# A change to a kernel

A Trainium2 kernel in raw Bass. Each change is traced through the code before it is run; then its result is given, and at the end why.

## The inputs

From the reference program:

~~~python
kernel_name = 'mk_xattn_ffn_d2_seqx_r4_c7b9ee'
~~~

The reference program's inputs, by name, type and shape:

~~~text
x: float32 [8, 256, 512]
ctx_2048: float32 [8, 256, 512]
L0_xattn_ssm_kernel: float32 [32, 512]
L0_xattn_D: float32 [32]
L0_ffn_router_w: float32 [512, 16]
L0_ffn_router_b: float32 [16]
L0_ffn_expert_w: float32 [512, 512]
L0_ffn_expert_b: float32 [512]
L1_xattn_Wh: float32 [4, 128, 128]
L1_xattn_wg_w: float32 [512, 512]
L1_xattn_wo_w: float32 [512, 512]
L1_xattn_gn_gamma: float32 [512]
L1_xattn_gn_beta: float32 [512]
L1_ffn_Wg: float32 [1408, 512]
L1_ffn_Wu: float32 [1408, 512]
L1_ffn_Wd: float32 [512, 1408]
L1_ffn_Wr: float32 [8, 512]
L1_ffn_Ag: float32 [8, 16, 512]
L1_ffn_Bg: float32 [8, 1408, 16]
L1_ffn_Au: float32 [8, 16, 512]
L1_ffn_Bu: float32 [8, 1408, 16]
L1_ffn_Ad: float32 [8, 16, 1408]
L1_ffn_Bd: float32 [8, 512, 16]
~~~

## The kernel

This version passes the check below. Parts that the changes do not touch are left out, as marked.

~~~python
from contextlib import ExitStack
import concourse.bass as bass
from concourse import mybir
F32 = mybir.dt.float32
F32R = mybir.dt.float32r
I32 = mybir.dt.int32
ALU = mybir.AluOpType
ACT = mybir.ActivationFunctionType
X_AXIS = mybir.AxisListType.X
P = 128
BATCH, SEQ, DIM = 8, 256, 512
TOKENS = BATCH * SEQ
TILES = TOKENS // P
KB = DIM // P
GROUP = 4
GROUPS = TILES // GROUP
GTOK = GROUP * P
EPS = 1e-5
GN_EPS = 1e-3
HEADS, HD = 32, 8
# ... lines 21 to 23 left out
EXPERTS = 16
CAPACITY = TOKENS // EXPERTS
BITS = 30
STEPS = BITS // 2
BIT_STEPS = 4
RHEADS = DIM // P
FE, RANK = 8, 16
DFF = 1408
CHUNKS = DFF // P
# ... lines 33 to 36 left out
def build(nc, x, ctx_in, taps, d_heads, consts, bits, rw, rb, ew, eb, wh, decay, wg, wo, gb,
# ... lines 38 to 48 left out
    with stack:
        start_of, primed = {}, []
        def sem(name, start=0):
            s = stack.enter_context(nc.semaphore(name))
            if start:
                start_of[s.name] = start
                primed.append((s, start))
            return s
        def sems(name, n, start=0):
            return [sem(f"{name}{i}", start) for i in range(n)]
        banks = stack.enter_context(nc.psum_tensor("banks", [P, 8, 512], F32))
        BASE = 16512
        CT_AT = BASE + 43008
        QT_AT, XH_AT, XL_AT, W_AT = (CT_AT + i * 32768 for i in (1, 2, 3, 4))
        def place(spot, *buffers):
            made = []
            for name, shape, dt in buffers:
                t = nc.alloc_sbuf_tensor_at(name, shape, dt, offset=spot)
                n = 4
                for s in shape[1:]:
                    n *= s
                spot += -(-n // 32) * 32
                made.append(t)
            assert spot <= BASE + 212832
            return made
        xres, cst, mhalf, stat6, mom, vare, rstd, nmr, gate = place(
# ... lines 75 to 77 left out
        xn, = place(BASE + 34816, ("xn", [P, GROUP, DIM], F32))
# ... lines 79 to 94 left out
        lg, st_, junk, eqs, scan, onesr, lsc, cnt, pre, met, over, vs = place(
            W_AT + 17408, ("lg", [P, TILES * EXPERTS], F32), ("st_", [P, 2 * P], F32), ("junk", [P, 3, 2 * P], F32),
            ("eqs", [P, 2 * P], F32), ("scan", [P, 2 * P], F32), ("onesr", [P, P], F32), ("lsc", [P, 2 * TILES], F32),
            ("cnt", [P, 8], F32), ("pre", [P, 8], I32), ("met", [P, 4], F32), ("over", [P, 1], F32),
            ("vs", [P, 16], F32))
# ... lines 100 to 103 left out
        ye, = place(XH_AT, ("ye", [P, KB * TOKENS], F32))
        xt, = place(XL_AT, ("xt", [P, KB * TOKENS], F32))
        ret, = place(XH_AT, ("ret", [P, TILES, DIM], F32))
        vh, vl, cch, ccl, whh, whl, grh, grl = place(
            QT_AT, ("vh", [P, TILES, P], F32R), ("vl", [P, TILES, P], F32R), ("cch", [P, 2, GTOK], F32R),
            ("ccl", [P, 2, GTOK], F32R), ("whh", [P, RHEADS, P], F32R), ("whl", [P, RHEADS, P], F32R),
            ("grh", [P, RHEADS, P], F32R), ("grl", [P, RHEADS, P], F32R))
        wht, = place(QT_AT, ("wht", [P, RHEADS, P], F32))
        mth, mtl, aw, ah, al, dmask, xxh, xxl = place(
# ... lines 113 to 125 stand in the diff
        lwf, = place(W_AT + 32256, ("lwf", [P, LW], F32))
        lwl, = place(W_AT + 32256, ("lwl", [P, LW], F32R))
        frc, = place(W_AT, ("frc", [P, KB, 2 * FE], F32R))
        ra0, = place(LW_AT + 4 * KB * FE, ("ra0", [P, 2, GTOK], F32))
        ra1, = place(W_AT + 32256 + 4 * KB * FE, ("ra1", [P, 2, GTOK], F32))
        xf, = place(XH_AT, ("xf", [P, GROUPS, 2, KB, GTOK], F32R))
        rhl, = place(XH_AT, ("rhl", [P, 2, 2, 4, GTOK], F32R))
        wst, guh, dnh, hf, silu, zf, zh, zl = place(
            CT_AT, ("wst", [P, 2, GU_W + DN_W], F32), ("guh", [P, 2, GU_W], F32R), ("dnh", [P, 2, DN_W], F32R),
# ... lines 135 to 141 left out
        rs2, rs1 = place(W_AT + 9216, ("rs2", [P, 2, GTOK], F32), ("rs1", [P, 2, GTOK], F32))
        spr, = place(CT_AT + 64512, ("spr", [2 * FE, 2 * P], F32))
        hot2, = place(W_AT + 1024 + 4096, ("hot2", [2 * FE, GTOK], F32))
        rs0, = place(W_AT + 19456, ("rs0", [P, 2, GTOK], F32))
        rt, rsm, rt8 = place(BASE + 34816, ("rt", [P, 6, TILES * FE], F32), ("rsm", [P, 5, TILES], F32),
                             ("rt8", [P, TILES * 4 * FE], F32))
        mk, = place(BASE + 34816, ("mk", [P, 4, GTOK], F32))
        r_made = (rs0, rs1, rs2, ra0)
# ... lines 150 to 155 stand in the diff
            return ap.rearrange("p (k n) -> p k n", k=KB)
        def turned_group(t, g):
            return t[:, :].rearrange("p (k n) -> p k n", k=KB)[:, :, bass.ts(g, GTOK)]
# ... lines 159 to 161 left out
            n = t.shape[2]
            return bass.AP(t[:, :, :].tensor, u * n + offset, [[t.shape[1] * n, P]] + dims)
# ... lines 164 to 170 stand in the diff
        kern_in, kern_ready, toep_written = sem("kern_in"), sem("kern_ready"), sem("toep_written")
        strip_in = sems("strip_in", 3)
# ... lines 173 to 176 left out
        o_turned, x_summed, pair_stats, pair_var, pair_pow, pair_rstd = (
            sem(n) for n in ("o_turned", "x_summed", "pair_stats", "pair_var", "pair_pow", "pair_rstd"))
        xn_ready, xn_turned, xth_ready, xtl_ready = (sem(n) for n in ("xn_ready", "xn_turned", "xth_ready", "xtl_ready"))
# ... lines 180 to 187 left out
        grh_ready, grl_ready, cch_ready, ccl_ready, xxh_ready, xxl_ready = (
            sem(n) for n in ("grh_ready", "grl_ready", "cch_ready", "ccl_ready", "xxh_ready", "xxl_ready"))
        m_done = sem("m_done")
        mv_done, sc_done = sems("mv_done", 2, 1), sems("sc_done", 2, 1)
        mth_ready, vh_ready = sem("mth_ready"), sem("vh_ready")
        mtl_ready, vl_ready = sems("mtl_ready", 2, 1), sems("vl_ready", 2, 1)
# ... lines 194 to 203 stand in the diff
            sem(n) for n in ("xfh_ready", "xfl_ready", "lf_out", "lf_copied", "lf_tok"))
        ra_done, ra_copied, r_vec, r_exp = (sem(n) for n in ("ra_done", "ra_copied", "r_vec", "r_exp"))
# ... lines 206 to 215 left out
        def raised(s):
            return start_of.get(s.name, 0)
        def hold(eng, s, value):
            eng.wait_ge(s, raised(s) + value)
            eng.sem_inc(passed, 1)
        def ln_stats(dve, st, g, src, ready, eps, wait=True):
            s = ln[st]
            dve.wait_ge(s["xn"], raised(s["xn"]) + GROUP * g)
            dve.sem_inc(passed, 1)
            for j in range(GROUP):
                ready(j)
                i = dve.bn_stats(stat6[:, j, :], src(j))
            i.then_inc(s["stats"], 1)
            dve.wait_ge(s["stats"], 2 * g + 1)
            dve.sem_inc(passed, 1)
            for j in range(GROUP):
                i = dve.bn_aggr(mom[:, j, :], stat6[:, j, :])
            i.then_inc(s["stats"], 1)
            dve.wait_ge(s["stats"], 2 * g + 2)
            dve.tensor_scalar(vare[:, 0, :], mom[:, :, 1], eps, None, ALU.add).then_inc(s["var"], 1)
            if wait:
                dve.wait_ge(s["rstd"], g + 1)
        def ln_apply(dve, st, j, src):
            dve.tensor_scalar(xn[:, j, :], src, mom[:, j, 0:1], rstd[:, j:j + 1],
                              ALU.subtract, ALU.mult).then_inc(ln[st]["xn"], 1)
# ... lines 241 to 243 left out
                pool.tensor_tensor(rstd[:, :], vare[:, 0, :], mhalf[:, :], ALU.pow).then_inc(ln[st]["rstd"], 1)
        def turn(pe, bank, src, signal):
            for k in range(KB):
                i = pe.transpose(banks[:, bank, k * P:(k + 1) * P], src[:, k, :], ident)
            i.then_inc(signal, 1)
        def product(pe, dst, wh_, wl_, mh_, ml_, first, last, check=False):
            pe.matmul(dst, wh_, mh_, start=first, stop=False, skip_group_check=check)
            pe.matmul(dst, wh_, ml_, start=False, stop=False, skip_group_check=check)
            return pe.matmul(dst, wl_, mh_, start=False, stop=last, skip_group_check=check)
        def after(eng, ends):
            for s, v in ends:
                eng.wait_ge(s, raised(s) + v)
        def heads(eng, start, first, second, weigh):
            start()
            for h in range(RHEADS - 1):
                second(h)
                first(h + 1)
                weigh(h)
            second(RHEADS - 1)
            weigh(RHEADS - 1)
        END_A = [(ct_copied, TILES), (qt_copied, TILES), (xa_turned, TILES)]
        END_CONV = [(conv_out, HEADS)]
# ... lines 266 to 285 stand in the diff
        def is_chunk(c, k):
            return isinstance(c, int) and c == k
        block = stack.enter_context(nc.Block())
        @block.sync
        def _(sp):
# ... lines 291 to 293 left out
            for g in range(GROUPS):
                for j in range(GROUP):
                    sp.wait_ge(c_in[j], raised(c_in[j]) + 16 * g)
                    sp.sem_inc(passed, 1)
                    sp.wait_ge(ctx_turned, raised(ctx_turned) + GROUP * g + j + 1 - GROUP)
                    sp.sem_inc(passed, 1)
                    sp.dma_start(cin[:, j, :], cr[GROUP * g + j]).then_inc(c_in[j], 16)
                if g == 0:
                    sp.wait_ge(kern_ready, 1)
                    sp.dma_start(bass.AP(toep, 0, [[P + DIM, HEADS], [1, P + DIM]]), kern[:, :]).then_inc(toep_written, 16)
# ... lines 304 to 308 left out
            for h in range(3, HEADS):
                sp.wait_ge(conv_done, h - 2)
                sp.dma_start(strip[:, h % 3, :], strip_of(h)).then_inc(strip_in[h % 3], 16)
                if h == 16:
# ... lines 313 to 330 stand in the diff
                sp.wait_ge(xfl_ready, GROUP * g + GROUP)
                if g == 0:
                    sp.dma_start(spr[:, :], spread).then_inc(lw_in, 16)
# ... lines 334 to 369 left out
            def out_rows(i):
                for j in range(GROUP):
                    sp.wait_ge(xo_ready, raised(xo_ready) + GROUP * i + j + 1)
                    sp.dma_start(outr[GROUP * ORDER[i] + j], xres[:, GROUP * ORDER[i] + j, :]).then_inc(out_written, 16)
# ... lines 374 to 378 left out
        def _(pool):
# ... lines 380 to 419 left out
            def pair_root(n):
                s = slice(2 * (n % 2), 2 * (n % 2) + 2)
                pool.wait_ge(pair_var, n + 1)
                pool.tensor_tensor(rstd[:, s], vare[:, 0, s], mhalf[:, s], ALU.pow).then_inc(pair_pow, 1)
                pool.wait_ge(pair_pow, n + 1)
                pool.tensor_tensor(nmr[:, s], vare[:, 1, s], rstd[:, s], ALU.mult).then_inc(pair_rstd, 1)
            def low(h, q):
                pool.wait_ge(cch_ready, 4 * h + q + 1)
                pool.tensor_tensor(ccl[:, q % 2, :], ct[:, bass.ds(h * TOKENS + q * GTOK, GTOK)],
                                   f(cch[:, q % 2, :]), ALU.subtract).then_inc(ccl_ready, 1)
            for n in range(TILES // 2):
                pair_root(n)
            pool.wait_ge(whh_ready, 1)
            pool.tensor_tensor(whl[:, :, :], whf[:, :, :], f(whh[:, :, :]), ALU.subtract).then_inc(whl_ready, 1)
            low(0, 0)
            low(0, 1)
            for n in range(TILES // 2, TILES):
# ... lines 437 to 469 stand in the diff
                pool.tensor_tensor(gul[:, u, :], wst[:, u, 0:GU_W], f(guh[:, u, :]), ALU.subtract).then_inc(gul_ready, 1)
            def slot(i, c, u, half):
                n = CHUNKS * i + c
                pool.wait_ge(dnh_ready, n + 1)
                pool.tensor_tensor(dnl[:, u, :], wst[:, u, GU_W:], f(dnh[:, u, :]), ALU.subtract).then_inc(dnl_ready, 1)
# ... lines 475 to 485 left out
        def _(act):
# ... lines 487 to 512 left out
            def spread(h):
# ... lines 514 to 518 left out
                rows = y[:, :, 0:4 * HD].rearrange("p m (d i) -> p m d i", d=4)
# ... lines 520 to 525 left out
            for h in range(HEADS):
# ... lines 527 to 531 left out
                if h == 5:
                    act.wait_ge(wB_in, 80)
                    act.activation(ewh[:, :, :], ewf[:, :, :], ACT.Copy)
                    act.activation(ebx[0:64, :], ebb[0:64, :], ACT.Copy)
                    act.activation(rwc[:, :, 0:EXPERTS], rwf[:, :, :], ACT.Copy).then_inc(wB_high, 1)
            after(act, END_CONV)
            def apply(n):
                act.wait_ge(pair_rstd, n + 1)
                for i in (2 * n, 2 * n + 1):
# ... lines 541 to 547 stand in the diff
                act.activation(turned(xth, t), split(banks[:, 4 + t % 2, :]), ACT.Copy).then_inc(xth_ready, 1)
            def logits_out(g):
                act.wait_ge(lgt_out, g + 1)
                act.activation(lgt[:, g % 2, :], banks[0:2 * EXPERTS, 2, :], ACT.Copy).then_inc(lgt_copied, 1)
            def expert_out(t):
                act.wait_ge(yw_done, t + 1)
                act.activation(turned(ye, t), split(banks[:, 6 + t % 2, :]), ACT.Copy).then_inc(yw_copied, 1)
# ... lines 555 to 585 left out
            def high_x(h, q):
                high(xxh, xt, sc_done, h, q).then_inc(xxh_ready, 1)
# ... lines 588 to 596 left out
            def start():
                left = list(range(IN_SEARCH, TILES))
                for n in range(TILES // 2):
                    apply(TILES // 2 + n)
                    if left:
                        expert_out(left.pop(0))
                    keep_turned(2 * n)
                    keep_turned(2 * n + 1)
                    if n == 6:
                        evac_m(0, 0)
                    if n == 7:
                        evac_m(0, 1)
                act.wait_ge(xt_copied, TILES)
                high_x(0, 0)
                high_x(0, 1)
            def first(h):
# ... lines 613 to 617 left out
                act.activation(ah[:, :], aw[:, :], ACT.Copy).then_inc(ah_ready, 1)
                evac_m(h, 0)
                evac_m(h, 1)
            def second(h):
# ... lines 622 to 625 left out
                high_x(h, 2)
                evac_m(h, 2)
                high_x(h, 3)
# ... lines 629 to 684 stand in the diff
                act.wait_ge(lf_out, g + 1)
                act.activation(lgf[:, g % 2, :], banks[0:2 * FE, 6, :], ACT.Copy).then_inc(lf_copied, 1)
# ... lines 687 to 716 stand in the diff
            keep_a(1, 0)
            high_f(14)
# ... lines 719 to 725 left out
            def high_r(i):
                if i == 0:
                    act.wait_ge(xf_spilled, 32)
                for q in range(2):
                    act.wait_ge(rf_ready, 2 * i + q + 1)
                    act.activation(rhl[:, i % 2, 0, q:4:2, :], rf[:, q:4:2, :], ACT.Copy).then_inc(rh_ready, 1)
# ... lines 732 to 756 left out
        def _(pe):
# ... lines 758 to 885 left out
            def project(h, q):
# ... lines 887 to 894 left out
                for i in range(4):
                    a, b = i * P, (i + 1) * P
                    mm = product(pe, banks[:, 2 + u, a:b], cch[:, u, a:b], ccl[:, u, a:b],
                                 whh[:, h, :], whl[:, h, :], True, True)
                mm.then_inc(mv_done[u], 1)
            def scores(h, q):
# ... lines 901 to 907 left out
                for b in range(2):
                    o = b * SEQ
                    first, last = q == 0 and b == 0, q == 3 and b == 1
                    product(pe, banks[:, 4, 0:SEQ], mth[:, u, o:o + P], mtl[:, u, o:o + P],
                            xxh[:, u, o:o + SEQ], xxl[:, u, o:o + SEQ], first, last)
                    mm = product(pe, banks[:, 5, 0:SEQ], mth[:, u, o + P:o + SEQ], mtl[:, u, o + P:o + SEQ],
                                 xxh[:, u, o:o + SEQ], xxl[:, u, o:o + SEQ], first, last)
                mm.then_inc(sc_done[u], 1)
            def start():
                for n in range(TILES // 2):
                    expert_parts((5, 4, 4, 4, KB * TILES)[n] if n < 5 else 0)
                    if n == 5:
                        project(0, 0)
                    if n == 6:
                        project(0, 1)
                    turn_c(2 * n)
                    turn_c(2 * n + 1)
            def first(h):
                project(h, 0)
                project(h, 1)
            def second(h):
# ... lines 929 to 934 left out
            def weigh(h):
                pe.wait_ge(al_ready, raised(al_ready) + h + 1)
                pe.wait_ge(vl_ready[0], raised(vl_ready[0]) + 2 * h + 2)
                pe.wait_ge(vl_ready[1], raised(vl_ready[1]) + 2 * h + 2)
                pe.wait_ge(ro_vec, raised(ro_vec) + 2 * h)
                for o, bank in enumerate((6, 5, 4, 6)):
                    half, i = o // 2, o % 2
                    if o == 3:
                        pe.wait_ge(ro_act, raised(ro_act) + 2 * h + 1)
                    for t in range(2):
                        a = t * SEQ + half * P
                        mm = product(pe, banks[:, bank, :].rearrange("p (b e) -> p b e", b=4), ah[:, a:a + P], al[:, a:a + P],
# ... lines 947 to 989 stand in the diff
                if g == 0:
                    pe.wait_ge(lwl_ready, 2)
                else:
                    pe.wait_ge(lf_copied, g)
                for k in range(KB):
                    for half in range(2):
                        mm = pe.matmul(banks[0:2 * FE, 6, :], frc[:, k, :], xf[:, g, half, k, :],
                                       start=k == 0 and half == 0, stop=k == KB - 1 and half == 1)
                mm.then_inc(lf_out, 1)
            def by_token_f(g):
                pe.wait_ge(lf_copied, g + 1)
                for j in range(GROUP):
                    a = (GROUP * g + j) * FE
                    mm = pe.matmul(banks[:, 7, a:a + FE], lgf[:, g % 2, j * P:(j + 1) * P], both8, start=True, stop=True)
                mm.then_inc(lf_tok, 1)
            def lora_a(g, side, first=0, end=KB):
# ... lines 1006 to 1012 stand in the diff
                    mm = product(pe, banks[:, bank, :], lwh[:, o + k * P:o + (k + 1) * P], lwl[:, o + k * P:o + (k + 1) * P],
                                 xf[:, g, 0, k, :], xf[:, g, 1, k, :], k == 0, k == KB - 1)
                if end == KB:
                    mm.then_inc(ra_done, 1)
# ... lines 1017 to 1043 left out
            for j in range(GROUP):
                at = (GROUP * ORDER[0] + j) * 4 * FE
                mm = pe.transpose(banks[0:2 * FE, 5, j * P:(j + 1) * P], rt8[:, at:at + 2 * FE], ident)
            mm.then_inc(hot_turned, 1)
            for g in range(GROUPS):
                mm = pe.transpose(banks[:, 4, g * P:(g + 1) * P], rt8[:, g * P:(g + 1) * P], ident)
# ... lines 1050 to 1056 stand in the diff
            def base(i, c, u):
                n = CHUNKS * i + c
# ... lines 1059 to 1062 left out
                for bank, o in ((6, 0), (7, DIM)):
# ... lines 1064 to 1067 left out
                    for k in range(KB):
                        a, b = o + k * P, o + (k + 1) * P
                        mm = product(pe, banks[:, bank, :], guh[:, u, a:b], gul[:, u, a:b],
# ... lines 1071 to 1082 left out
            def down(i, c, u, part):
                n = CHUNKS * i + c
                first, last = is_chunk(c, 0), is_chunk(c, CHUNKS - 1)
# ... lines 1086 to 1101 left out
                for s in (1, 2):
                    pe.wait_ge(hl_ready[s], raised(hl_ready[s]) + n + 1)
                    mm = product(pe, banks[:, 3 + s, :], dnh[:, u, DIM:], dnl[:, u, DIM:],
# ... lines 1105 to 1133 left out
        def _(dve):
# ... lines 1135 to 1148 left out
            for h in range(HEADS):
                u = h % 2
                y = banks[:, 4 * u:4 * u + 4, :].rearrange("p l (b c) -> p (l b) c", b=BATCH)
                rows = y[:, :, 0:4 * HD].rearrange("p m (d i) -> p m d i", d=4)
# ... lines 1153 to 1163 left out
                dve.tensor_reduce(head_cols(qt, h), view(pr, u, 0, [[HD * HD, MB], [HD, HD], [1, HD]]),
                                  X_AXIS, ALU.add).then_inc(conv_out, 1)
            after(dve, END_CONV)
            def add_conv(t):
                dve.wait_ge(o_turned, t + 1)
                dve.tensor_tensor(xres[:, t, :], xres[:, t, :], banks[:, t % 2, :], ALU.add).then_inc(x_summed, 1)
            def pair(n):
                s = 2 * (n % 2)
                if n >= 2:
                    dve.wait_ge(xn_ready, 2 * n - 2)
# ... lines 1174 to 1182 stand in the diff
                    i = dve.bn_aggr(mom[:, s + j, :], stat6[:, s + j, :])
# ... lines 1184 to 1190 stand in the diff
                    .then_inc(xtl_ready, 1)
            add_conv(0)
            add_conv(1)
            for n in range(TILES // 2):
                pair(n)
                if n == 0:
                    dve.wait_ge(wB_high, 1)
                    dve.tensor_tensor(ebx[32:64, :], ebb[32:64, :], f(ebx[32:64, :]), ALU.subtract).then_inc(wB_ready, 1)
# ... lines 1199 to 1332 left out
            def start():
                gated_sum(0)
                gated_sum(1)
                for n in range(TILES // 2):
                    pair(TILES // 2 + n)
                    if n < TILES // 2 - 1:
                        gated_sum(2 * n + 2)
                        gated_sum(2 * n + 3)
                low_m(0, 0)
                low_m(0, 1)
                low_x(0, 0)
                low_x(0, 1)
                dve.wait_ge(decay_in, 16)
            def first(h):
# ... lines 1347 to 1352 left out
            def second(h):
# ... lines 1354 to 1361 left out
            def weigh(h):
                if h == RHEADS - 1:
                    floor(h)
                    low_a(h)
                for half, bank in ((0, 5), (1, 6)):
                    dve.wait_ge(ao_done, raised(ao_done) + 4 * h + 2 * half + 2)
                    dve.sem_inc(passed, 1)
                    dve.tensor_copy(batches(ret_out)[:, 4:8, half, bass.ts(h, P)],
# ... lines 1370 to 1412 stand in the diff
                cols = slice(j * P, (j + 1) * P)
                dve.wait_ge(xfh_ready, t + 1)
                dve.tensor_tensor(xf[:, g, 1, :, cols], split(banks[:, 4 + t % 2, :]), f(xf[:, g, 0, :, cols]), ALU.subtract)\
                    .then_inc(xfl_ready, 1)
            def cut_gu(n, half, u):
# ... lines 1418 to 1426 stand in the diff
                low_f(t)
                if t == TILES - 3:
# ... lines 1429 to 1566 left out
    low = 1 << _np.arange(BITS - 2, -1, -2)
# ... lines 1568 to 1609 left out
~~~

## The check

Each version is built for the chip and then run in the instruction-level simulator with its race detector on. The run must end, and the outputs must be finite and agree with the reference within bounds. A version can fail by a data race, a semaphore race, a deadlock, NaN or inf, wrong values, a read of memory that it has not written, or a refusal by the build. The simulator fills memory that was never written with NaN and refuses most reads of bytes that still belong to an earlier tile.

## Change 1, to the kernel above

~~~diff
--- before.py
+++ after.py
@@ -113,13 +113,20 @@
             W_AT + 1024, ("mth", [P, 2, GTOK], F32R), ("mtl", [P, 2, GTOK], F32R), ("aw", [P, 2 * SEQ], F32),
             ("ah", [P, 2 * SEQ], F32R), ("al", [P, 2 * SEQ], F32R), ("dmask", [P, RHEADS, 2 * SEQ], F32),
             ("xxh", [P, 2, GTOK], F32R), ("xxl", [P, 2, GTOK], F32R))
-        wgf, wof, wgh, wgl, woh, wol, xeh, xel = place(
-            CT_AT, ("wgf", [P, KB, DIM], F32), ("wof", [P, KB, DIM], F32), ("wgh", [P, KB, DIM], F32R),
-            ("wgl", [P, KB, DIM], F32R), ("woh", [P, KB, DIM], F32R), ("wol", [P, KB, DIM], F32R),
-            ("xeh", [P, KB, GTOK], F32R), ("xel", [P, KB, GTOK], F32R))
+        wgf, = place(CT_AT, ("wgf", [P, KB, DIM], F32))
+        wgh, wgl = place(CT_AT + 8192, ("wgh", [P, KB, DIM], F32R), ("wgl", [P, KB, DIM], F32R))
+        wr0, = place(CT_AT, ("wr0", [P, KB, GTOK], F32))
+        wr1, woh, wol, xe1, xe2 = place(
+            CT_AT + 24576, ("wr1", [P, KB, GTOK], F32), ("woh", [P, KB, DIM], F32R), ("wol", [P, KB, DIM], F32R),
+            ("xe1", [P, KB, GTOK], F32R), ("xe2", [P, KB, GTOK], F32R))
+        xe0, = place(BASE + 34816, ("xe0", [P, KB, GTOK], F32R))
+        wof, = place(W_AT + 1024, ("wof", [P, KB, DIM], F32))
         zt, uh, ul, gbc = place(
             W_AT + 1024, ("zt", [P, KB, GTOK], F32), ("uh", [P, KB, GTOK], F32R), ("ul", [P, KB, GTOK], F32R),
             ("gbc", [P, 2 * KB], F32))
+        xtr, = place(XL_AT, ("xtr", [P, KB * TOKENS], F32R))
+        wk, xe = (wr0, wr1), (xe0, xe1, xe2, xe1)
+        W_BANKS = ((0, 1, 2, 3),) + 3 * ((7, 5, 4, 6),)
         LW = KB * FE + 2 * DIM + DIM
         LW_AT = W_AT + 25632
         lwh, = place(LW_AT, ("lwh", [P, LW], F32R))
@@ -150,6 +157,10 @@
         r_used = (rs2, ra0, ra1, ra0)
         def f(ap):
             return ap.bitcast(F32)
+        def xel(g, k):
+            return xtr[:, k * TOKENS + g * GTOK:k * TOKENS + (g + 1) * GTOK]
+        def xt_part(g, k):
+            return xt[:, k * TOKENS + g * GTOK:k * TOKENS + (g + 1) * GTOK]
         def turned(t, tile):
             return t[:, :].rearrange("p (k n) -> p k n", k=KB)[:, :, bass.ts(tile, P)]
         def split(ap):
@@ -164,7 +175,7 @@
         s_const = sem("const_in")
         s_set, pick_set = sem("small_set"), sem("pick_set")
         passed = sem("passed")
-        ln = {st: {k: sem(f"{st}_{k}", 1 if k == "xn" else 0) for k in ("stats", "var", "rstd", "xn")} for st in "AE"}
+        ln = {st: {k: sem(f"{st}_{k}", 1 if k == "xn" else 0) for k in ("stats", "var", "rstd", "xn")} for st in "A"}
         x_in, c_in = sems("x_in", 4), sems("c_in", 4, 16)
         ctx_turned, ct_copied = sem("ctx_turned", GROUP), sem("ct_copied", GROUP)
         xa_turned, qt_copied = sem("xa_turned", GROUP), sem("qt_copied", GROUP)
@@ -194,10 +205,11 @@
         a_read, a_abs, a_ready, ah_ready = sem("a_read", 1), sem("a_abs"), sem("a_ready"), sem("ah_ready")
         al_ready, ao_done = sem("al_ready", 1), sem("ao_done", 1)
         ro_act, ro_vec = sem("ro_act", 1), sem("ro_vec", 1)
-        wg_in, wo_in, wE_high, wE_ready = sem("wg_in"), sem("wo_in"), sem("wE_high"), sem("wE_ready")
-        xeh_ready, xel_ready, wt_done = sem("xeh_ready"), sem("xel_ready"), sem("wt_done", 1)
-        y_turned, zt_ready, zu_ready, uh_ready = sem("y_turned", GROUP), sem("zt_ready"), sem("zu_ready", 1), sem("uh_ready")
-        ul_ready, wo_done, x3_ready = sem("ul_ready", 1), sem("wo_done", GROUP), sem("x3_ready", GROUP)
+        wg_in, wo_in, wgh_ready, wgl_ready, woh_ready, wol_ready = (
+            sem(n) for n in ("wg_in", "wo_in", "wgh_ready", "wgl_ready", "woh_ready", "wol_ready"))
+        xeh_ready, xel_ready, wt_done, wr_ready = (sem(n) for n in ("xeh_ready", "xel_ready", "wt_done", "wr_ready"))
+        zt_ready, zu_ready, uh_ready, ul_ready = (sem(n) for n in ("zt_ready", "zu_ready", "uh_ready", "ul_ready"))
+        wo_done, x3_ready = sem("wo_done"), sem("x3_ready")
         lw_in, lwh_ready, lwl_ready = sem("lw_in"), sem("lwh_ready"), sem("lwl_ready")
         wst_in = sems("wst_in", 2)
         xfh_ready, xfl_ready, lf_out, lf_copied, lf_tok = (
@@ -266,20 +278,9 @@
         END_T = [(t_vec, T_GATED + 1), (yw_copied, TILES)]
         IN_SEARCH = 11
         END_D = [(ro_act, 2 * RHEADS), (ro_vec, 2 * RHEADS)]
-        END_E = [(x3_ready, TILES)]
         def batches(t):
             return t.rearrange("p (b t) e -> p b t e", t=2)
         ret_out = ret[:, :, :]
-        EARLY = 1
-        def gated(eng, start, turned_and_gate, out_rows):
-            start()
-            turned_and_gate(0, True)
-            with eng.Fori(1, GROUPS - 1, 1) as g:
-                turned_and_gate(g, True)
-                out_rows(g - 1)
-            turned_and_gate(GROUPS - 1, False)
-            out_rows(GROUPS - 2)
-            out_rows(GROUPS - 1)
         def chunks(eng, i, slot):
             for c in range(CHUNKS):
                 slot(i, c, (i + c) % 2, (CHUNKS * i + c) // 2)
@@ -313,18 +314,20 @@
                     sp.dma_start(whf[:, :, :], wh).then_inc(wh_in, 16)
             after(sp, END_T)
             sp.dma_start(dmask[:, :, :], decay).then_inc(decay_in, 16)
-            sp.wait_ge(ccl_ready, 4 * RHEADS)
+            sp.wait_ge(ccl_ready, 4)
             sp.dma_start(wgf[:, :, :], wg).then_inc(wg_in, 16)
+            for u in range(2):
+                sp.wait_ge(sc_done[u], raised(sc_done[u]) + 2 * RHEADS)
             sp.dma_start(wof[:, :, :], wo).then_inc(wo_in, 16)
             after(sp, END_D)
-            sp.dma_start(gbc[:, :], gb).then_inc(wo_in, 16)
+            sp.dma_start(gbc[:, :], gb).then_inc(lw_in, 16)
             for a, src in ((0, wr), (KB * FE, ag), (KB * FE + DIM, au), (KB * FE + 2 * DIM, bd)):
                 sp.dma_start(lwf[:, a:a + src.shape[1]], src).then_inc(lw_in, 16)
             def load(n, u, c):
                 sp.wait_ge(dnl_ready, raised(dnl_ready) + n - 1)
                 sp.sem_inc(passed, 1)
                 sp.dma_start(wst[:, u, :], chunk_w[c]).then_inc(wst_in[u], 16)
-            sp.wait_ge(wE_ready, 2)
+            sp.wait_ge(xfl_ready, 1)
             load(0, 0, 0)
             load(1, 1, 1)
             for g in range(2):
@@ -437,33 +440,45 @@
                 pair_root(n)
             low(0, 2)
             low(0, 3)
-            with pool.Fori(1, RHEADS, 1) as h:
-                for q in range(4):
-                    low(h, q)
-            after(pool, END_D)
-            def rstd_e(g):
-                pool.wait_ge(ln["E"]["var"], g + 1)
-                pool.tensor_tensor(rstd[:, :], vare[:, 0, :], mhalf[:, :], ALU.pow).then_inc(ln["E"]["rstd"], 1)
-            def nothing(g):
-                pass
-            def low_xe(g):
-                pool.wait_ge(xeh_ready, g + 1)
-                pool.sem_inc(passed, 1)
-                pool.tensor_tensor(xel[:, :, :], turned_group(xt, g), f(xeh[:, :, :]), ALU.subtract)\
-                    .then_inc(xel_ready, 1)
-            def start():
-                rstd_e(0)
-                low_xe(0)
-            def prepare(g, more):
-                if more:
-                    rstd_e(g + 1)
-                    low_xe(g + 1)
-            gated(pool, start, prepare, nothing)
+            def low_xe(g, k):
+                pool.wait_ge(xeh_ready, KB * g + k + 1)
+                pool.wait_ge(xxl_ready, 4 * k + g + 1)
+                pool.tensor_tensor(xel(g, k), xt_part(g, k), f(xe[g][:, k, :]), ALU.subtract).then_inc(xel_ready, 1)
+            for h in range(1, RHEADS):
+                low(h, 0)
+                low(h, 1)
+                if h == 1:
+                    low_xe(0, 0)
+                if h == 2:
+                    pool.wait_ge(wg_in, 16)
+                    for k in range(KB):
+                        pool.tensor_copy(wgh[:, k, :], wgf[:, k, :]).then_inc(wgh_ready, 1)
+                    low_xe(0, 1)
+                if h == 3:
+                    for k in range(KB):
+                        pool.wait_ge(wgh_ready, k + 1)
+                        pool.tensor_tensor(wgl[:, k, :], wgf[:, k, :], f(wgh[:, k, :]), ALU.subtract).then_inc(wgl_ready, 1)
+                    low_xe(0, 2)
+                low(h, 2)
+                low(h, 3)
+            low_xe(0, 3)
+            for g in (1, 2):
+                for k in range(KB):
+                    low_xe(g, k)
+            for n in range(TILES, TILES + TILES // 2):
+                pair_root(n)
+                if n < TILES + KB:
+                    k = n - TILES
+                    pool.wait_ge(woh_ready, k + 1)
+                    pool.tensor_tensor(wol[:, k, :], wof[:, k, :], f(woh[:, k, :]), ALU.subtract).then_inc(wol_ready, 1)
+                if n == TILES + KB + 1:
+                    for k in range(KB):
+                        low_xe(3, k)
             pool.wait_ge(lwh_ready, 1)
             pool.tensor_tensor(lwl[:, KB * FE:], lwf[:, KB * FE:], f(lwh[:, KB * FE:]), ALU.subtract).then_inc(lwl_ready, 1)
             pool.tensor_tensor(frc[:, :, FE:], lwf[:, 0:KB * FE].rearrange("p (k e) -> p k e", k=KB), f(frc[:, :, 0:FE]),
                                ALU.subtract).then_inc(lwl_ready, 1)
-            for n in range(TILES, TILES + TILES // 2):
+            for n in range(TILES + TILES // 2, 2 * TILES):
                 pair_root(n)
             def cut_gu(n, u):
                 pool.wait_ge(guh_ready, n + 1)
@@ -541,7 +556,8 @@
                     j = i % GROUP
                     if i >= GROUP:
                         act.wait_ge(xn_turned, i - GROUP + 1)
-                    act.activation(xn[:, j, :], xres[:, i % TILES, :], ACT.Identity,
+                    rows = ret if 2 * TILES <= i < 3 * TILES else xres
+                    act.activation(xn[:, j, :], rows[:, i % TILES, :], ACT.Identity,
                                    bias=nmr[:, j:j + 1], scale=rstd[:, j:j + 1]).then_inc(xn_ready, 1)
             def high(t):
                 act.wait_ge(xn_turned, t + 1)
@@ -629,56 +645,94 @@
                 evac_m(h, 3)
                 evac_v(h, 2)
                 evac_v(h, 3)
+            def high_xe(g, k):
+                act.activation(xe[g][:, k, :], xt_part(g, k), ACT.Copy).then_inc(xeh_ready, 1)
+            def keep_w(g, jb):
+                act.wait_ge(wt_done, KB * g + jb + 1)
+                if g >= 2:
+                    act.wait_ge(zu_ready, KB * (g - 2) + KB)
+                act.activation(wk[g % 2][:, jb, :], banks[:, W_BANKS[g][jb], :], ACT.Copy).then_inc(wr_ready, 1)
             def weigh(h):
                 if h == RHEADS - 1:
+                    act.wait_ge(mv_done[0], raised(mv_done[0]) + 2 * RHEADS)
+                    act.wait_ge(mv_done[1], raised(mv_done[1]) + 2 * RHEADS)
+                    for k in range(KB):
+                        high_xe(1, k)
                     act.wait_ge(a_ready, h + 1)
                     act.activation(ah[:, :], aw[:, :], ACT.Copy).then_inc(ah_ready, 1)
+                    for k in range(KB):
+                        high_xe(2, k)
+                    for jb in range(KB):
+                        keep_w(0, jb)
                 for half, bank in ((0, 6), (1, 4)):
                     act.wait_ge(ao_done, raised(ao_done) + 4 * h + 2 * half + 1)
                     act.sem_inc(passed, 1)
                     act.activation(batches(ret_out)[:, 0:4, half, bass.ts(h, P)],
                                    banks[:, bank, :].rearrange("p (b e) -> p b e", b=4), ACT.Copy).then_inc(ro_act, 1)
+                if h < 2:
+                    if h == 0:
+                        act.wait_ge(xn_turned, 2 * TILES)
+                    high_xe(0, 2 * h)
+                    high_xe(0, 2 * h + 1)
             heads(act, start, first, second, weigh)
-            after(act, END_D)
-            def high_x(g):
-                act.wait_ge(wt_done, raised(wt_done) + KB * g)
-                act.sem_inc(passed, 1)
-                act.activation(xeh[:, :, :], turned_group(xt, g), ACT.Copy).then_inc(xeh_ready, 1)
-            def start():
-                act.wait_ge(wg_in, 16)
-                act.activation(wgh[:, :, :], wgf[:, :, :], ACT.Copy).then_inc(wE_high, 1)
-                high_x(0)
-                act.wait_ge(wo_in, 32)
-                act.activation(woh[:, :, :], wof[:, :, :], ACT.Copy).then_inc(wE_high, 1)
-            def scaled(g, more):
-                act.wait_ge(ul_ready, raised(ul_ready) + GROUP * g)
+            act.wait_ge(ao_done, raised(ao_done) + 4 * RHEADS)
+            act.wait_ge(wo_in, 16)
+            for k in range(KB):
+                act.activation(woh[:, k, :], wof[:, k, :], ACT.Copy).then_inc(woh_ready, 1)
+            def scaled(g):
+                if g == 0:
+                    act.wait_ge(wol_ready, KB)
+                    act.wait_ge(lw_in, 80)
+                else:
+                    act.wait_ge(ul_ready, GROUP * g)
                 for j in range(GROUP):
-                    act.wait_ge(y_turned, raised(y_turned) + GROUP * g + j + 1)
+                    act.wait_ge(xn_turned, 2 * TILES + GROUP * g + j + 1)
                     for k in range(KB):
                         i = act.activation(zt[:, k, j * P:(j + 1) * P], banks[:, j, k * P:(k + 1) * P], ACT.Identity,
                                            bias=gbc[:, KB + k:KB + k + 1], scale=gbc[:, k:k + 1])
                     i.then_inc(zt_ready, 1)
-                if more:
-                    high_x(g + 1)
-                if isinstance(g, int) and g == 0:
-                    high_u(0)
-                    act.wait_ge(lw_in, 64)
-                    act.activation(lwh[:, KB * FE:], lwf[:, KB * FE:], ACT.Copy)
-                    act.activation(frc[:, :, 0:FE], lwf[:, 0:KB * FE].rearrange("p (k e) -> p k e", k=KB), ACT.Copy)\
-                        .then_inc(lwh_ready, 1)
             def high_u(g):
-                act.wait_ge(zu_ready, raised(zu_ready) + KB * g + KB)
+                act.wait_ge(zu_ready, KB * g + KB)
                 for j in range(GROUP):
                     a, b = j * P, (j + 1) * P
-                    act.wait_ge(wo_done, raised(wo_done) + GROUP * g + j + 1 - GROUP)
+                    if g > 0:
+                        act.wait_ge(wo_done, GROUP * (g - 1) + j + 1)
                     act.activation(uh[:, :, a:b], zt[:, :, a:b], ACT.Copy).then_inc(uh_ready, 1)
-            def out_rows(g):
-                if not isinstance(g, int) or g < GROUPS - 1:
-                    high_u(g + 1)
-            gated(act, start, scaled, out_rows)
+            apply(TILES)
+            keep_w(1, 0)
+            apply(TILES + 1)
+            keep_w(1, 1)
+            keep_w(1, 2)
+            keep_w(1, 3)
+            scaled(0)
+            apply(TILES + 2)
+            keep_w(2, 0)
+            apply(TILES + 3)
+            keep_w(2, 1)
+            high_u(0)
+            keep_w(2, 2)
+            keep_w(2, 3)
+            scaled(1)
+            apply(TILES + 4)
+            apply(TILES + 5)
+            for k in range(KB):
+                high_xe(3, k)
+            act.wait_ge(lw_in, 80)
+            act.activation(lwh[:, KB * FE:], lwf[:, KB * FE:], ACT.Copy)
+            act.activation(frc[:, :, 0:FE], lwf[:, 0:KB * FE].rearrange("p (k e) -> p k e", k=KB), ACT.Copy)\
+                .then_inc(lwh_ready, 1)
+            high_u(1)
+            for jb in range(KB):
+                keep_w(3, jb)
+            scaled(2)
+            apply(TILES + 6)
+            apply(TILES + 7)
+            high_u(2)
+            scaled(3)
+            high_u(3)
             def high_f(t):
                 g, j = divmod(t, GROUP)
-                act.wait_ge(xn_turned, 2 * TILES + t + 1)
+                act.wait_ge(xn_turned, 3 * TILES + t + 1)
                 act.activation(xf[:, g, 0, :, j * P:(j + 1) * P], split(banks[:, 4 + t % 2, :]), ACT.Copy)\
                     .then_inc(xfh_ready, 1)
             def logits_copied(g):
@@ -687,30 +741,30 @@
             def keep_a(g, side):
                 act.wait_ge(ra_done, 2 * g + side + 1)
                 act.activation(r_made[g][:, side, :], banks[:, 2 * (g % 2) + side, :], ACT.Copy).then_inc(ra_copied, 1)
-            apply(TILES)
-            apply(TILES + 1)
+            apply(TILES + 8)
+            apply(TILES + 9)
             high_f(0)
             high_f(1)
-            apply(TILES + 2)
+            apply(TILES + 10)
             high_f(2)
             high_f(3)
-            apply(TILES + 3)
+            apply(TILES + 11)
             high_f(4)
             high_f(5)
             logits_copied(0)
-            apply(TILES + 4)
+            apply(TILES + 12)
             high_f(6)
             high_f(7)
             keep_a(0, 0)
-            apply(TILES + 5)
+            apply(TILES + 13)
             high_f(8)
             high_f(9)
             logits_copied(1)
             keep_a(0, 1)
-            apply(TILES + 6)
+            apply(TILES + 14)
             high_f(10)
             high_f(11)
-            apply(TILES + 7)
+            apply(TILES + 15)
             high_f(12)
             high_f(13)
             logits_copied(2)
@@ -947,43 +1001,69 @@
                                      batches(vh[:, :, :])[:, 4 * i:4 * i + 4, t, :],
                                      batches(vl[:, :, :])[:, 4 * i:4 * i + 4, t, :], t == 0, t == 1)
                     mm.then_inc(ao_done, 1)
-            heads(pe, start, first, second, weigh)
-            after(pe, END_D)
-            def turned_and_gate(g, more):
+            def gate(g):
+                pe.wait_ge(wgl_ready, KB)
+                pe.wait_ge(xel_ready, KB * g + KB)
+                for jb in range(KB):
+                    if g == 0 and jb >= 2:
+                        pe.wait_ge(vl_ready[jb - 2], raised(vl_ready[jb - 2]) + 2 * RHEADS)
+                    if g == 1 and jb == 1:
+                        pe.wait_ge(ro_act, raised(ro_act) + 2 * RHEADS)
+                        pe.wait_ge(ro_vec, raised(ro_vec) + 2 * RHEADS)
+                    if g >= 2:
+                        pe.wait_ge(wr_ready, KB * (g - 1) + jb + 1)
+                    for k in range(KB):
+                        mm = product(pe, banks[:, W_BANKS[g][jb], :], wgh[:, k, jb * P:(jb + 1) * P],
+                                     wgl[:, k, jb * P:(jb + 1) * P], xe[g][:, k, :], xel(g, k), k == 0, k == KB - 1)
+                    mm.then_inc(wt_done, 1)
+            def weigh_last(h):
+                if h == RHEADS - 1:
+                    gate(0)
+                weigh(h)
+            heads(pe, start, first, second, weigh_last)
+            def turn_y(g):
                 for j in range(GROUP):
-                    pe.wait_ge(ln["E"]["xn"], raised(ln["E"]["xn"]) + GROUP * g + j + 1)
-                    if not isinstance(g, int) or g > 0:
+                    pe.wait_ge(xn_ready, 2 * TILES + GROUP * g + j + 1)
+                    if g == 0:
+                        pe.wait_ge(wr_ready, j + 1)
+                    else:
                         pe.wait_ge(zt_ready, GROUP * (g - 1) + j + 1)
-                        pe.wait_ge(x3_ready, raised(x3_ready) + GROUP * (g - 2) + j + 1)
-                    turn(pe, j, split(xn[:, j, :]), y_turned)
-                pe.wait_ge(wE_ready, 1)
-                pe.wait_ge(xel_ready, g + 1)
-                for jb in range(KB):
-                    pe.wait_ge(zu_ready, raised(zu_ready) + KB * g)
-                    for k in range(KB):
-                        mm = product(pe, banks[:, 4 + jb, :], wgh[:, k, jb * P:(jb + 1) * P], wgl[:, k, jb * P:(jb + 1) * P],
-                                     xeh[:, k, :], xel[:, k, :], k == 0, k == KB - 1)
-                    mm.then_inc(wt_done, 1)
+                    if g >= 2:
+                        pe.wait_ge(x3_ready, GROUP * (g - 2) + j + 1)
+                    turn(pe, j, split(xn[:, j, :]), xn_turned)
             def out_rows(g):
+                pe.wait_ge(wol_ready, KB)
                 for j in range(GROUP):
-                    pe.wait_ge(ul_ready, raised(ul_ready) + GROUP * g + j + 1)
-                    if not isinstance(g, int) or g < GROUPS - 1:
+                    pe.wait_ge(ul_ready, GROUP * g + j + 1)
+                    if g < GROUPS - 1:
                         pe.wait_ge(zt_ready, GROUP * (g + 1) + j + 1)
                     else:
-                        pe.wait_ge(x3_ready, raised(x3_ready) + GROUP * (g - 1) + j + 1)
+                        pe.wait_ge(x3_ready, GROUP * (g - 1) + j + 1)
                     for k in range(KB):
                         mm = product(pe, banks[:, j, :], uh[:, k, j * P:(j + 1) * P], ul[:, k, j * P:(j + 1) * P],
                                      woh[:, k, :], wol[:, k, :], k == 0, k == KB - 1)
                     mm.then_inc(wo_done, 1)
-                    if isinstance(g, int) and g == GROUPS - 1 and j > 0:
+                    if g == GROUPS - 1 and j > 0:
                         turn_f(2 * j - 2)
                         turn_f(2 * j - 1)
             def turn_f(t):
-                pe.wait_ge(xn_ready, 2 * TILES + t + 1)
+                pe.wait_ge(xn_ready, 3 * TILES + t + 1)
+                if t < 2:
+                    pe.wait_ge(wr_ready, KB * GROUPS)
                 if t >= 2:
                     pe.wait_ge(xfl_ready, t - 1)
                 turn(pe, 4 + t % 2, split(xn[:, t % GROUP, :]), xn_turned)
-            gated(pe, lambda: None, turned_and_gate, out_rows)
+            gate(1)
+            turn_y(0)
+            gate(2)
+            turn_y(1)
+            out_rows(0)
+            gate(3)
+            turn_y(2)
+            out_rows(1)
+            turn_y(3)
+            out_rows(2)
+            out_rows(3)
             A0, U0, B0 = KB * FE, KB * FE + DIM, KB * FE + 2 * DIM
             def logits_f(g):
                 pe.wait_ge(xfl_ready, GROUP * g + GROUP)
@@ -1006,7 +1086,7 @@
                 bank, o = 2 * (g % 2) + side, (A0, U0)[side]
                 if first == 0:
                     if g < 2:
-                        pe.wait_ge(x3_ready, raised(x3_ready) + TILES)
+                        pe.wait_ge(x3_ready, TILES)
                     else:
                         pe.wait_ge(ra_copied, 2 * (g - 2) + side + 1)
                 for k in range(first, end):
@@ -1050,7 +1130,7 @@
             mm.then_inc(hot_turned, 1)
             lora_a(3, 1)
             pe.wait_ge(hot_ready, 1)
-            pe.wait_ge(lw_in, 80)
+            pe.wait_ge(lw_in, 96)
             for q in range(2):
                 pe.wait_ge(ra_copied, 2 * 2 + q + 1)
                 pe.matmul(banks[:, q, :], spr[:, q * P:(q + 1) * P], hot2[:, :], start=True, stop=True).then_inc(hot_turned, 1)
@@ -1174,9 +1254,10 @@
                 for j in range(2):
                     if n < TILES:
                         dve.wait_ge(x_summed, 2 * n + j + 1)
-                    else:
-                        dve.wait_ge(x3_ready, raised(x3_ready) + 2 * (n - TILES) + j + 1)
-                    i = dve.bn_stats(stat6[:, s + j, :], xres[:, (2 * n + j) % TILES, :])
+                    elif n >= TILES + TILES // 2:
+                        dve.wait_ge(x3_ready, 2 * n + j + 1 - 3 * TILES)
+                    rows = ret if TILES <= n < TILES + TILES // 2 else xres
+                    i = dve.bn_stats(stat6[:, s + j, :], rows[:, (2 * n + j) % TILES, :])
                 i.then_inc(pair_stats, 1)
                 dve.wait_ge(pair_stats, 2 * n + 1)
                 for j in range(2):
@@ -1184,7 +1265,8 @@
                 i.then_inc(pair_stats, 1)
                 dve.wait_ge(pair_stats, 2 * n + 2)
                 dve.tensor_scalar(vare[:, 1, s:s + 2], mom[:, s:s + 2, 0], -1.0, None, ALU.mult)
-                dve.tensor_scalar(vare[:, 0, s:s + 2], mom[:, s:s + 2, 1], EPS, None, ALU.add).then_inc(pair_var, 1)
+                eps = GN_EPS if TILES <= n < TILES + TILES // 2 else EPS
+                dve.tensor_scalar(vare[:, 0, s:s + 2], mom[:, s:s + 2, 1], eps, None, ALU.add).then_inc(pair_var, 1)
             def low(t):
                 dve.wait_ge(xth_ready, t + 1)
                 dve.tensor_tensor(turned(xtl, t), split(banks[:, 4 + t % 2, :]), f(turned(xth, t)), ALU.subtract)\
@@ -1370,43 +1452,27 @@
                                     banks[:, bank, :].rearrange("p (b e) -> p b e", b=4)).then_inc(ro_vec, 1)
             heads(dve, start, first, second, weigh)
             after(dve, END_D)
-            def norm_e(g):
-                ln_stats(dve, "E", g, lambda j: ret[:, GROUP * g + j, :], lambda j: None, GN_EPS)
-                for j in range(GROUP):
-                    dve.wait_ge(y_turned, raised(y_turned) + GROUP * g + j + 1 - GROUP)
-                    ln_apply(dve, "E", j, ret[:, GROUP * g + j, :])
-            def start():
-                norm_e(0)
-                dve.wait_ge(wE_high, 1)
-                dve.tensor_tensor(wgl[:, :, :], wgf[:, :, :], f(wgh[:, :, :]), ALU.subtract).then_inc(wE_ready, 1)
-                dve.wait_ge(wE_high, 2)
-                dve.tensor_tensor(wol[:, :, :], wof[:, :, :], f(woh[:, :, :]), ALU.subtract).then_inc(wE_ready, 1)
+            def gated_features(g):
+                for jb in range(KB):
+                    dve.wait_ge(wr_ready, KB * g + jb + 1)
+                    dve.wait_ge(zt_ready, GROUP * g + GROUP)
+                    dve.scalar_tensor_tensor(zt[:, jb, :], wk[g % 2][:, jb, :], 0.0, zt[:, jb, :], ALU.max, ALU.mult)\
+                        .then_inc(zu_ready, 1)
             def low_u(g, j):
                 a, b = j * P, (j + 1) * P
                 dve.wait_ge(uh_ready, GROUP * g + j + 1)
                 dve.tensor_tensor(ul[:, :, a:b], zt[:, :, a:b], f(uh[:, :, a:b]), ALU.subtract).then_inc(ul_ready, 1)
-            def gated_features(g, more):
-                if more:
-                    norm_e(g + 1)
-                for jb in range(KB):
-                    dve.wait_ge(wt_done, raised(wt_done) + KB * g + jb + 1)
-                    dve.wait_ge(zt_ready, GROUP * g + GROUP)
-                    dve.scalar_tensor_tensor(zt[:, jb, :], banks[:, 4 + jb, :], 0.0, zt[:, jb, :], ALU.max, ALU.mult)\
-                        .then_inc(zu_ready, 1)
-                if isinstance(g, int) and g == 0:
-                    for j in range(GROUP):
-                        low_u(0, j)
             def out_rows(g):
                 for j in range(GROUP):
-                    if isinstance(g, int) and g == GROUPS - 1:
-                        pair(TILES + j)
+                    if g == GROUPS - 1:
+                        pair(TILES + 8 + j)
                         if j >= 2:
                             low_f(2 * j - 4)
                             low_f(2 * j - 3)
-                    dve.wait_ge(wo_done, raised(wo_done) + GROUP * g + j + 1)
+                    dve.wait_ge(wo_done, GROUP * g + j + 1)
                     dve.tensor_tensor(xres[:, GROUP * g + j, :], xres[:, GROUP * g + j, :], banks[:, j, :], ALU.add)\
                         .then_inc(x3_ready, 1)
-                    if not isinstance(g, int) or g < GROUPS - 1:
+                    if g < GROUPS - 1:
                         low_u(g + 1, j)
             def low_f(t):
                 g, j = divmod(t, GROUP)
@@ -1418,9 +1484,24 @@
                 dve.wait_ge(wst_in[u], 16 * half + 16)
                 dve.wait_ge(up_ready, raised(up_ready) + 3 * n - 3)
                 dve.tensor_copy(guh[:, u, :], wst[:, u, 0:GU_W]).then_inc(guh_ready, 1)
-            gated(dve, start, gated_features, out_rows)
+            for n in range(4):
+                pair(TILES + n)
+            gated_features(0)
+            for j in range(GROUP):
+                low_u(0, j)
+            pair(TILES + 4)
+            pair(TILES + 5)
+            gated_features(1)
+            out_rows(0)
+            pair(TILES + 6)
+            pair(TILES + 7)
+            gated_features(2)
+            out_rows(1)
+            gated_features(3)
+            out_rows(2)
+            out_rows(3)
             for n in range(4, TILES // 2):
-                pair(TILES + n)
+                pair(TILES + 8 + n)
                 low_f(2 * n - 4)
                 low_f(2 * n - 3)
             for t in range(TILES - 4, TILES):
~~~

### Trace

1. Diff in order.
- Placement: wgf, wgh/wgl, wr0, wr1, woh, wol, xe0..xe2, wof and xtr are placed over older buffers; `W_BANKS` is added.
- Helpers `xel(g, k)` and `xt_part` appear. The E layer-norm semaphores go, and several semaphores lose their start values.
- `END_E` and `gated` go.
- SP: wgf waits for ccl_ready 4, wof for sc_done, gbc counts on lw_in, and the first load waits for xfl_ready.
- Pool: unrolled heads, low_xe, wgh/wgl/wol, and pairs 16 to 31.
- ACT: high_xe, keep_w and scaled are unrolled. PE: gate, turn_y, out_rows. DVE: pairs 16 to 23 read ret; gated_features reads wk.

2. Placement in bytes, from CT_AT. wgf and wr0 take 0..8192, wgh ..16384, wgl ..24576, wr1 ..32768, woh ..40960, wol ..49152, xe1 ..57344, xe2 ..65536. The old holders are ct chunks 0, 1, 2, 3 (8192 bytes each), then vh, vl, cch+ccl, and whh/whl/grh/grl. xe0 covers xn exactly. wof covers mth and mtl exactly. xtr is xt itself.

3. Can the wgf DMA hit a live ct chunk 0? `sp.wait_ge(ccl_ready, 4)` is met after low(0,3), and each low waits for cch_ready, so both the Pool and the ACT reads are over. wgh is written in trip h=2, after low(1,3); wgl in trip h=3, after low(2,3). wgh and wgl are ordered by wgh_ready k+1, as the Trainium skill asks of dependent reads on an engine. Every writer precedes gate through `pe.wait_ge(wgl_ready, KB)`.

4. Does in-place xel destroy xt too soon? low_xe(g,k) waits for xeh_ready 4g+k+1. ACT emits 0,0 and 0,1 (weigh 0), 0,2 and 0,3 (weigh 1), groups 1 and 2 (weigh 3), group 3 later, so the counts match. xxl_ready 4k+g+1 is the low_x(k,g) count, which follows the ACT high of that part. Values 1, 5, 9, 13 are used for g=0 and 16 for (3,3). No later reader of that part appears apart from gate.

5. xe0 over xn: the first write waits for `xn_turned, 2 * TILES`, all 32 transposes. xn is rewritten by apply(16), and its own wait (29) would not protect xe0. However, keep_w(0,3) earlier on ACT waited for wt_done 4, and gate(0) waited for xel_ready 4, so both readers have ended.

6. xe1 and xe2 over cch/ccl/whh/grh: weigh(3) waits for both mv_done at raised+8. Two per head per slot over four heads is 8, so every project is done. xe[3] is xe1 again; high_xe(3) follows keep_w(1,3), hence gate(1) and low_xe(1) are over.

7. woh over vh: ACT waits for ao_done at raised+16, four per head. wol over vl follows woh_ready. wof waits for sc_done raised+8 on each slot, so the last readers of mth/mtl have ended. zt over wof: scaled(0) waits for wol_ready 4. uh over aw/ah/al/dmask follows the last ao_done.

8. Is Pool in a cycle with ACT at h=1? low_xe(0,0) stands after low(1,1) and needs weigh(0) on ACT. ACT weigh(0) needs PE weigh(0), which comes after project(1,0) and project(1,1), which need only ccl up to (1,1). At h=2 xeh 2 is already there; at h=3 xeh 3 comes from weigh(1). The insides of `first` and `second` are partly left out, but the printed order makes no cycle.

9. weigh(3): ACT waits for wt_done 1..4. PE gate(0) needs xel_ready 4 and, for banks 2 and 3, vl_ready raised+8, the same value as weigh's 2h+2 at h=3. It needs nothing ACT issues after high_xe(2). Banks 0 and 1 have no printed wait in gate(0); the lines that fill and drain them for project are left out. The scores of head 3 precede gate on PE and consume mtl, so nothing printed shows a collision.

10. gate(1) banks 7,5,4,6: jb=1 waits for ro_act and ro_vec raised+8, so banks 4, 5, 6 are drained. Bank 7's ACT reader, expert_out, lies in `start`, and xel_ready 8 is later than weigh(3) on ACT. gate(2) waits for wr_ready 5..8, gate(3) for 9..12: the same bank's last drain.

11. Gated stage, first trip. pair(16) waits for xn_ready 30, pair(18) for 34 (apply 16), pair(19) for 36 (apply 17). Pool's trip n=19 gives wol_ready 4, and scaled(0) needs it only after apply(17). keep_w(2,0) waits for zu_ready 4, from gated_features(0), which waits for zt_ready 4 and wr_ready 1..4. low_u(0) gives ul_ready 4 for scaled(1).

12. Middle trip. pair(21) needs xn_ready 40 (apply 19). Pool n=21 issues pair_root(21), then low_xe(3), which needs high_xe(3) after apply(21); that needs pair_rstd 22, already produced. high_u(1) needs wo_done 1..4 from out_rows(0), whose waits are ul_ready 1..4 and zt_ready 5..8. turn_y(2) waits for x3_ready 1..4 from DVE out_rows(0), which stands before pair(22) on DVE. No cycle there.

13. Last trip. turn_y(3) waits for x3_ready 5..8; high_u(3) for wo_done 9..12; out_rows(3) for x3_ready 9..12. PE turn_f(0) stands after row 1 and needs xn_ready 49 from apply(24), which needs pair(24), with x3_ready 1. DVE low_f(0) at j=2 needs xfh_ready 1, after turn_f(0). turn_f(2) needs xfl_ready 1, and PE row 2 precedes it, so DVE row 2 is not starved. pair(31) waits for x3_ready 16, the total.

14. Tail. `sp.wait_ge(xfl_ready, 1)`: low_f(0) follows gated_features(3) on DVE, which follows wr_ready 16, so gate reads of wgh/wgl and wk reads are over before wst lands. The exact wst width is not printed, but the earlier version loaded it past only wgf and wof, 16384 bytes. spr, over the end of xe2, waits for xfl_ready 4. xf over ret: DVE's and ACT's ret reads precede high_f(0). xf over xtr: turn_f(0) and turn_f(1) wait for wr_ready 16.

15. lw_in: gb plus four is 80; spr makes 96. ACT's 80 needs all five full increments because spr is issued later, and PE's 96 needs all. That respects the Trainium skill's warning that only the full DMA count means the data has landed.

16. Legality. The gate multiply now takes two SBUF inputs starting at partition 0, so the quadrant hazard the Trainium skill's VectorE page describes is absent. Pool operands are all SBUF. The PE function's local name `gate` hides a tensor `gate`; whether the omitted PE lines use it is unseen. eps is GN_EPS for pairs 16..23, and rows pick ret for exactly i=32..47.

17. Forecast: nothing printed fails. The riskiest access is the in-place xel over xt, closed by `pool.wait_ge(xxl_ready, 4 * k + g + 1)` together with xeh_ready. The remaining doubt is the omitted handling of banks 0 and 1 and hidden names. The version is expected to pass.

Verdict before the run: it passes the check (chance of passing: 83 in 100).

### Result

The version passed the check. It also gave the right result on a Trainium2 chip.

## Why change 1 passed

A near version failed with a semaphore race:

~~~text
SemaphoreRace: SP (I-330) increments semaphore 192:wo_in from 16 to 32 and is not ordered after Activation (I-2379)'s wait for it >= 16, which can be met by SP (I-327) (incremented it to 16) and also by this update: on hardware the wait may pass after either.
~~~

From that version to this one:

~~~diff
--- before.py
+++ after.py
@@ -321,5 +321,5 @@
             sp.dma_start(wof[:, :, :], wo).then_inc(wo_in, 16)
             after(sp, END_D)
-            sp.dma_start(gbc[:, :], gb).then_inc(wo_in, 16)
+            sp.dma_start(gbc[:, :], gb).then_inc(lw_in, 16)
             for a, src in ((0, wr), (KB * FE, ag), (KB * FE + DIM, au), (KB * FE + 2 * DIM, bd)):
                 sp.dma_start(lwf[:, a:a + src.shape[1]], src).then_inc(lw_in, 16)
@@ -472,5 +472,5 @@
                     pool.wait_ge(woh_ready, k + 1)
                     pool.tensor_tensor(wol[:, k, :], wof[:, k, :], f(woh[:, k, :]), ALU.subtract).then_inc(wol_ready, 1)
-                if n == TILES + KB:
+                if n == TILES + KB + 1:
                     for k in range(KB):
                         low_xe(3, k)
@@ -683,5 +683,5 @@
                 if g == 0:
                     act.wait_ge(wol_ready, KB)
-                    act.wait_ge(wo_in, 32)
+                    act.wait_ge(lw_in, 80)
                 else:
                     act.wait_ge(ul_ready, GROUP * g)
@@ -718,5 +718,5 @@
             for k in range(KB):
                 high_xe(3, k)
-            act.wait_ge(lw_in, 64)
+            act.wait_ge(lw_in, 80)
             act.activation(lwh[:, KB * FE:], lwf[:, KB * FE:], ACT.Copy)
             act.activation(frc[:, :, 0:FE], lwf[:, 0:KB * FE].rearrange("p (k e) -> p k e", k=KB), ACT.Copy)\
@@ -1131,5 +1131,5 @@
             lora_a(3, 1)
             pe.wait_ge(hot_ready, 1)
-            pe.wait_ge(lw_in, 80)
+            pe.wait_ge(lw_in, 96)
             for q in range(2):
                 pe.wait_ge(ra_copied, 2 * 2 + q + 1)
~~~

The easiest place to break is the counting of two DMAs on one semaphore. ACT now needs `wo` early, at `act.wait_ge(wo_in, 16)`.

In the near version SP also sent `gbc` with `.then_inc(wo_in, 16)`, issued after `END_D`. END_D depends neither on that ACT wait nor on the landing of `wo`. The message says so: SP I-330 raises wo_in from 16 to 32, unordered after Activation I-2379's wait for 16. The rule is the message's, and the Trainium skill's DMA page agrees: in-flight DMAs sharing a semaphore can fill each other's count.

Here `gbc` counts on lw_in, so wo_in has one increment. Both ACT waits become 80, the sum of `gbc` and four `lwf` loads. `spr` is the sixth and cannot meet them early: SP waits for xfl_ready 4, which follows high_f(0) to high_f(3), after both waits in ACT's order. PE waits for 96. Before change 1, `gbc` also used wo_in, but the only wait was for the total, 32.

The near version's `if n == TILES + KB:` likely also deadlocks (not run to that end). low_xe(3, 0) would need high_xe(3, 0), behind apply(21), which waits for pair_rstd 22 from Pool's later pair_root(21). `TILES + KB + 1` puts pair_root(21) first.

The trace in hindsight. Step 15 decided it: 16 for gbc plus 64 gives 80, and 96 with spr. It says spr "is issued later", which holds through xfl_ready 4 and ACT's order, a chain it does not write out. Nothing in the trace notes that wo_in has a single increment, the very point of the near version's message. Step 12 correctly closed the Pool placement at n=21.

Step 13 is incomplete at "with x3_ready 1": pair(24) waits for 1 and 2; both come from group 0, so the finding stands. Step 10 overstates at "xel_ready 8 is later than weigh(3) on ACT": xel_ready 8 follows only the high_xe(1, k) calls at the head of weigh(3). Those still come after `start`, so its finding on bank 7 stands.

Steps 4, 8 and 9 leaned on left-out lines (low_x, project, the drains of banks 0 and 1). Step 14 inferred the wst width. The pass settles these in the simulator, and the chip run gave the right result.

To carry over. When a change adds an earlier wait on a semaphore that counts several DMAs, check that no later DMA's increment can meet it: give it one DMA, wait for the total, or find the chain that issues the later DMA after the wait or after the increments that the wait counts. When work moves between engines' unrolled orders, trace its waits through both queues.
